# A change to a kernel

A Trainium2 kernel in raw Bass. Each change is traced through the code before it is run; then its result is given, and at the end why.

## The inputs

From the reference program:

~~~python
kernel_name = 'mk_flamingo_gated_d1_seqx_r2_9a1a53'
~~~

The reference program's inputs, by name, type and shape:

~~~text
x: float32 [8, 512, 512]
ctx_1024: float32 [8, 512, 512]
g_xattn: float32 [1]
g_ffn: float32 [1]
L0_xattn_w_sim: float32 [1536]
L0_xattn_b_sim: float32 [1]
L0_xattn_W_qv: float32 [2048, 512]
L0_xattn_b_qv: float32 [512]
L0_ffn_Wq: float32 [512, 512]
L0_ffn_Wk: float32 [512, 512]
L0_ffn_Ws: float32 [512, 40]
L0_ffn_Wd: float32 [512, 40]
L0_ffn_Wv: float32 [5, 512, 64]
L0_ffn_Wo: float32 [5, 64, 512]
~~~

## The kernel

This version passes the check below. Parts that the changes do not touch are left out, as marked.

~~~python
from contextlib import ExitStack
from dataclasses import dataclass
import concourse.bass as bass
from concourse import mybir
F32 = mybir.dt.float32
F32R = mybir.dt.float32r
I32 = mybir.dt.int32
BF16 = mybir.dt.bfloat16
ALU = mybir.AluOpType
ACT = mybir.ActivationFunctionType
AX_X = mybir.AxisListType.X
P = 128
EPS = 1e-5
PASSES = ((0, 0), (0, 1), (1, 0))
def mean_rstd(dve, part, stats, size, mean, work, rstd, done, count):
    both, diff, var, guess = work[:, 0:2], work[:, 2], work[:, 3], work[:, 4]
    def written(n):
        dve.wait_ge(done, count + n)
    if part == 0:
        by_kind = stats.rearrange("p t k -> p k t")
        dve.tensor_tensor(both, by_kind[:, 1:3], by_kind[:, 4:6], ALU.add).then_inc(done, 1)
        dve.tensor_tensor(diff, by_kind[:, 1], by_kind[:, 4], ALU.subtract).then_inc(done, 1)
# ... lines 23 to 45 left out
ROOT_PARTS = 14
ROOT_STEPS = 17
@dataclass
class Both:
    ident: object
    x1_norm: object
    x1_stats: object
# ... lines 53 to 75 left out
def cross_attention(nc, block, both, x, ctx, ctx_t, g_xattn, w_sim, w_sim_cols, b_sim, w_qv, b_qv, x1, w_vsd, wq, wk):
    B, T, D = x.shape
    NT, ND = T // P, D // P
    assert NT == ND == 4
    with ExitStack() as mem:
        def sb(name, shape, dt=F32):
            return mem.enter_context(nc.sbuf_tensor(name, shape, dt))
        def sem(name):
            return mem.enter_context(nc.semaphore(name))
        ident, x1_norm, x1_stats = both.ident, both.x1_norm, both.x1_stats
        stage, spare, x_sb, tmp = both.stage, both.spare, both.x_sb, both.tmp
        ones = sb("ones", [P, P])
# ... lines 88 to 126 left out
        ps_f = mem.enter_context(nc.psum_tensor("ps_f", [P, 2, D], F32))
        ps_s = mem.enter_context(nc.psum_tensor("ps_s", [P, 2, T], F32))
        ps_h = mem.enter_context(nc.psum_tensor("ps_h", [P, 2, T], F32))
        ps_t = mem.enter_context(nc.psum_tensor("ps_t", [P, 4, P], F32))
        ps_b = mem.enter_context(nc.psum_tensor("ps_b", [P, T], F32))
        cols_loaded = sem("cols_loaded")
        dots_loaded = sem("dots_loaded")
# ... lines 134 to 159 left out
        ew1_biased = sem("ew1_biased")
# ... lines 161 to 193 left out
        def of(dram, b):
            return dram[bass.ds(b, 1)].rearrange("o p t d -> (o p) t d")
        def cast_hi(act, pair, k, operand):
            return act.activation(pair[:, 0, k, :], operand[:, k, :], ACT.Copy)
        def take_lo(eng, pair, k, operand):
            return eng.tensor_tensor(pair[:, 1, k, :], operand[:, k, :], pair[:, 0, k, :].bitcast(F32), ALU.subtract)
        def stage_loaded(eng, b, t, use):
            eng.wait_ge(slot_loaded[t], b * (3 * 16) + use * 16 - 16)
        def first_x_loaded(eng, t):
            eng.wait_ge(slot_loaded[t], 16)
        def ctx_source(eng, b, t, first):
            if first:
                eng.wait_ge(c0_loaded[t], 16)
                return weh_raw
            stage_loaded(eng, b, t, 2)
            return stage
        def ctx_t_source(eng, b, k, first):
            if first:
                eng.wait_ge(ct0_loaded[k], 16)
                return x_sb
            stage_loaded(eng, b, k, 1)
            return stage
        e_sb = stage
        wh_raw, weh_raw = we_raw, wc_raw
        @block.sync
        def _(sp):
            def load_x(b, first=False, second=False):
                for t in range(NT):
                    if second:
                        sp.wait_ge(et_ps, t + 1)
                    elif not first:
                        sp.wait_ge(c_lo, b * NT - NT + t + 1)
                    sp.dma_start(stage[:, t, :], of(x_dram, b)[:, t, :]).then_inc(slot_loaded[t], 16)
            def load_ctx_t(b):
                for k in range(ND):
                    sp.wait_ge(et_ps, b * NT + k + 1)
                    sp.wait_ge(ew1_ready, b * NT + k + 1)
                    sp.dma_start(stage[:, k, :], of(ct_dram, b)[:, k, :]).then_inc(slot_loaded[k], 16)
            def load_ctx(b):
                for t in range(NT):
                    sp.wait_ge(ct_lo, b * ND + t + 1)
                    sp.dma_start(stage[:, t, :], of(c_dram, b)[:, t, :]).then_inc(slot_loaded[t], 16)
            def load_first_ctx_t():
                for k in range(ND):
                    sp.dma_start(x_sb[:, k, :], of(ct_dram, 0)[:, k, :]).then_inc(ct0_loaded[k], 16)
            def load_first_ctx():
                for t in range(NT):
                    sp.dma_start(weh_raw[:, t, :], of(c_dram, 0)[:, t, :]).then_inc(c0_loaded[t], 16)
            def load_residual(b):
                sp.dma_start(x_sb[:], of(x_dram, b)).then_inc(res_loaded, 16)
            def store(b, t):
                sp.wait_ge(x1_ready, b * NT + t + 1)
                sp.dma_start(of(x1_dram, b)[:, t, :], x_sb[:, t, :]).then_inc(x1_stored, 16)
            def next_loads(b, more):
                load_ctx_t(b + 1)
                load_ctx(b + 1)
                for t in range(NT - 2):
                    store(b, t)
                if more:
                    load_x(b + 2)
                for t in range(NT - 2, NT):
                    store(b, t)
                sp.wait_ge(x1_stored, (b + 1) * NT * 16)
                sp.wait_ge(x1_stats_done, (b + 1) * NT)
                load_residual(b + 1)
            load_x(0, True)
            sp.dma_start(w_cols[:], w_sim_cols).then_inc(cols_loaded, 16)
            load_first_ctx_t()
            sp.dma_start(w1_row[:], w_sim[0:D].partition_broadcast(P)).then_inc(dots_loaded, 16)
            sp.dma_start(bsim_col[:], b_sim.partition_broadcast(P)).then_inc(dots_loaded, 16)
            load_first_ctx()
            sp.dma_start(gate_raw[:], g_xattn.partition_broadcast(P)).then_inc(bias_loaded, 16)
            sp.dma_start(bias_row[:], b_qv.partition_broadcast(P)).then_inc(bias_loaded, 16)
            sp.dma_start(wh_raw[:], w_blocks[1]).then_inc(wh_loaded, 16)
            load_x(1, second=True)
            sp.wait_ge(c_lo, NT)
            sp.dma_start(weh_raw[:], w_blocks[2]).then_inc(weh_loaded, 16)
            sp.wait_ge(ct_lo, ND)
            load_residual(0)
            sp.wait_ge(w_lo, ND)
            sp.dma_start(we_raw[:], w_blocks[0]).then_inc(wraw_loaded, 16)
            sp.wait_ge(w_lo, 2 * ND)
            sp.dma_start(wc_raw[:], w_blocks[3]).then_inc(wraw_loaded, 16)
            with sp.Fori(0, B - 2) as b:
                next_loads(b, True)
            next_loads(B - 2, False)
            sp.wait_ge(c_lo, B * NT)
            sp.dma_start(stage[:], of(x1_dram, 0)).then_inc(ahead_loaded, 16)
            sp.wait_ge(wec_ready, B * ND)
            sp.dma_start(we_raw[:, :, 0:w_vsd.shape[1]], w_vsd.rearrange("(k p) n -> p k n", p=P)).then_inc(both.wx_loaded, 16)
            sp.dma_start(wc_raw[:], wq.rearrange("(k p) n -> p k n", p=P)).then_inc(both.wq_loaded, 16)
            sp.wait_ge(wec_lo, B * ND)
            sp.dma_start(tmp[:], wk.rearrange("(k p) n -> p k n", p=P)).then_inc(both.wk_loaded, 16)
            for t in range(NT):
                store(B - 1, t)
        @block.gpsimd
        def _(pool):
            pool.memset(ident[:], 0.0).then_inc(ident_ready, 1)
            pool.memset(ones[:], 1.0).then_inc(ident_ready, 1)
            pool.wait_ge(ident_ready, 2)
            pool.affine_select(out=ident[:], in_=ident[:], compare_op=ALU.not_equal, fill=1.0, base=0,
                               pattern=[[-1, P]], channel_multiplier=1).then_inc(ident_ready, 1)
            def ctx_lo(b, first=False):
                for t in range(NT):
                    pool.wait_ge(c_hi, b * NT + t + 1)
                    take_lo(pool, c_2, t, weh_raw if first else stage).then_inc(c_lo, 1)
            def weight_lo(pair, raw, before, tiles):
                for k in tiles:
                    pool.wait_ge(w_hi, before + k + 1)
                    take_lo(pool, pair, k, raw).then_inc(w_lo, 1)
            def row_lo(b, k):
                pool.wait_ge(et_hi, b * ND + k + 1)
                take_lo(pool, e_t2, k, e_t).then_inc(et_lo, 1)
            def rows_lo(b):
                for k in range(ND):
                    row_lo(b, k)
            def scaled_lo(b, k):
                pool.wait_ge(eh_hi, b * ND + k + 1)
                take_lo(pool, eh_t2, k, tmp).then_inc(eh_lo, 1)
            def rest(b):
                for k in range(ND):
                    scaled_lo(b, k)
                    if k:
                        add_bias(b, k - 1)
            def add_bias(b, t):
                if t == 0:
                    pool.wait_ge(bias_ready, 1)
                    pool.wait_ge(res_loaded, b * 16 + 16)
                pool.tensor_tensor(x_sb[:, t, :], x_sb[:, t, :], bias_row[:], ALU.add).then_inc(xb_ready, 1)
            pool.wait_ge(es_lo, NT - 1)
            ctx_lo(0, True)
            pool.wait_ge(newton, 2 * ROOT_STEPS)
            weight_lo(wh, wh_raw, 0, range(ND))
            weight_lo(weh, weh_raw, ND, range(ND))
            for k in range(ND):
                scaled_lo(0, k)
                row_lo(0, k)
            pool.wait_ge(wec_ready, ND)
            add_bias(0, 0)
            add_bias(0, 1)
            add_bias(0, 2)
            ctx_lo(1)
            add_bias(0, NT - 1)
            rows_lo(1)
            with pool.Fori(0, B - 2) as b:
                rest(b + 1)
                ctx_lo(b + 2)
                add_bias(b + 1, NT - 1)
                rows_lo(b + 2)
            rest(B - 1)
            add_bias(B - 1, NT - 1)
            for k in range(ND):
                pool.wait_ge(both.wq_hi, k + 1)
                take_lo(pool, c_t2, k, wc_raw).then_inc(both.wq_lo, 1)
        def turned_e(t):
            return ps_s[:, 0, :].rearrange("p (k t) -> p k t", k=ND) if t % 2 else ps_t[:]
        first_turned = [ps_t[:]] + [bank.rearrange("p (k t) -> p k t", k=ND)
                                    for bank in (ps_f[:, 0, :], ps_f[:, 1, :], ps_h[:, 0, :])]
        turned_y = [ps_h[:, 0, :], ps_s[:, 0, :], ps_s[:, 1, :], ps_t[:].rearrange("p k t -> p (k t)")]
        @block.scalar
        def _(act):
            def copy_e(b, t, first=False):
                act.wait_ge(et_ps, b * NT + t + 1)
                act.activation(e_t[:, :, t * P:(t + 1) * P], first_turned[t] if first else turned_e(t),
                               ACT.Copy).then_inc(et_copied, 1)
            def first_scaled_hi(t):
                cols = slice(t * P, (t + 1) * P)
                act.wait_ge(es_ready, t + 1)
                act.activation(es_t2[:, 0, :, cols], tmp[:, :, cols], ACT.Copy).then_inc(es_hi, 1)
            def ctx_t_hi(b, k, first):
                cast_hi(act, c_t2, k, ctx_t_source(act, b, k, first)).then_inc(ct_hi, 1)
            def scaled_e_hi(b, k):
                act.wait_ge(es_ready, b * ND + k + 1)
                act.activation(es_t2[:, 0, k, :], tmp[:, k, :], ACT.Copy).then_inc(es_hi, 1)
            def ctx_hi(b, first, tiles=range(NT)):
                for t in tiles:
                    cast_hi(act, c_2, t, ctx_source(act, b, t, first)).then_inc(c_hi, 1)
            def weights_hi(pair, raw, loaded, tiles):
                act.wait_ge(loaded, 16)
                for k in tiles:
                    cast_hi(act, pair, k, raw).then_inc(w_hi, 1)
            def rows_hi(b, tiles):
                for k in tiles:
                    act.activation(e_t2[:, 0, k, :], e_t[:, k, :], ACT.Copy).then_inc(et_hi, 1)
            def softmax_exp(b, t):
                act.wait_ge(nmax_ready, b * NT + t + 1)
                if t >= 2:
                    act.wait_ge(at_ps, b * NT + t - 1)
                act.activation(a_sb[:, t % 2, :], ps_s[:, t % 2, :], ACT.Exp, bias=nmax[:, t:t + 1],
                               accum_out=den[:, t:t + 1]).then_inc(a_exp, 1)
            def probs_hi(b, t):
                act.wait_ge(at_ps, b * NT + t + 1)
                act.activation(a_t2[:, 0, :, t * P:(t + 1) * P], ps_t[:], ACT.Copy).then_inc(at_hi, 1)
            def normalise(b, t):
                act.wait_ge(rden_ready, b * NT + t + 1)
                act.activation(a_sb[:, t % 2, :], a_sb[:, t % 2, :], ACT.Copy, scale=rden[:, t:t + 1]).then_inc(a_ready, 1)
            def softmax(b):
                for t in range(NT + 1):
                    if t < NT:
                        softmax_exp(b, t)
                    if t:
                        probs_hi(b, t - 1)
            def attended(b, first, more):
                if not first:
                    act.wait_ge(feat_ps, b * NT)
                    rows_hi(b, range(ND))
                for k in range(ND):
                    act.wait_ge(ht_ps, b * ND + k + 1)
                    act.activation(h_t2[:, 0, k, :], ps_h[:, k % 2, :], ACT.Copy).then_inc(ht_hi, 1)
                    if k == int(first):
                        act.wait_ge(b_dve, b * 6 + 4)
                        act.activation(bexp[:], mtot[:], ACT.Exp, bias=ngmax[:, 0:1],
                                       accum_out=bsum[:, 0:1]).then_inc(bexp_ready, 1)
                    act.wait_ge(eh_ready, b * ND + k + 1)
                    act.activation(eh_t2[:, 0, k, :], tmp[:, k, :], ACT.Copy).then_inc(eh_hi, 1)
                for k in range(ND):
                    act.wait_ge(wec_ready, b * ND + k + 1)
                    act.activation(wec[:, 0, k, :], tmp[:, k, :], ACT.Copy).then_inc(wec_hi, 1)
                    if more and k in (1, 2):
                        if k == 1:
                            act.wait_ge(hc_ready, b * ND + ND)
                            act.wait_ge(et_lo, b * ND + ND)
                        copy_e(b + 1, k - 1)
            def front(b):
                for t in range(2, NT):
                    copy_e(b, t)
                for k in range(ND):
                    ctx_t_hi(b, k, False)
                    scaled_e_hi(b, k)
                ctx_hi(b, False)
            def first_softmax():
                for k in range(ND):
                    ctx_t_hi(0, k, True)
                first_scaled_hi(0)
                copy_e(0, 0, True)
                ctx_hi(0, True, (0, 1))
                first_scaled_hi(1)
                copy_e(0, 1, True)
                softmax_exp(0, 0)
                first_scaled_hi(2)
                normalise(0, 0)
                copy_e(0, 2, True)
                softmax_exp(0, 1)
                probs_hi(0, 0)
                first_scaled_hi(3)
                normalise(0, 1)
                copy_e(0, 3, True)
                probs_hi(0, 1)
                softmax_exp(0, 2)
                normalise(0, 2)
                ctx_hi(0, True, (2, 3))
                probs_hi(0, 2)
                softmax_exp(0, 3)
                normalise(0, 3)
                probs_hi(0, 3)
                weights_hi(wh, wh_raw, wh_loaded, range(ND))
                rows_hi(0, range(ND))
                act.wait_ge(bias_loaded, 2 * 16)
                act.activation(gate[:], gate_raw[:], ACT.Tanh).then_inc(gate_ready, 1)
                act.wait_ge(gate_ready, 1)
                act.activation(bias_row[:], bias_row[:], ACT.Copy, scale=gate[:, 0:1]).then_inc(bias_ready, 1)
                weights_hi(weh, weh_raw, weh_loaded, range(ND))
            first_softmax()
            attended(0, True, True)
            with act.Fori(0, B - 2) as b:
                front(b + 1)
                softmax(b + 1)
                attended(b + 1, False, True)
            front(B - 1)
            softmax(B - 1)
            attended(B - 1, False, False)
            act.wait_ge(ahead_loaded, 16)
# ... lines 466 to 482 left out
        def _(dve):
            def row_stats(b, t, first=False):
                if first:
                    first_x_loaded(dve, t)
                else:
                    stage_loaded(dve, b, t, 0)
                dve.bn_stats(stats[:, t, :], stage[:, t, :]).then_inc(stats_done, 1)
            def root(b, part):
                if part == 0:
                    dve.wait_ge(stats_done, b * NT + NT)
                mean_rstd(dve, part, stats[:], D, mean[:], work[:], rstd[:], newton, b * ROOT_STEPS)
            def normalise_x(b, t):
                if t == 0:
                    dve.wait_ge(newton, b * ROOT_STEPS + ROOT_STEPS)
                dve.tensor_scalar(e_sb[:, t, :], e_sb[:, t, :], mean[:, t:t + 1], rstd[:, t:t + 1],
                                  ALU.subtract, ALU.mult).then_inc(e_ready, 1)
            def row_dot(b, t):
                dve.wait_ge(e_ready, b * NT + t + 1)
                if t >= 2:
                    dve.wait_ge(ew1_ready, b * NT + t - 1)
                dve.tensor_tensor_reduce(out=junk[:, t % 2, :], in0=e_sb[:, t, :], in1=w1_row[:], scale=1.0,
                                         scalar=0.0, op0=ALU.mult, op1=ALU.add,
                                         accum_out=ew1[:, t:t + 1]).then_inc(ew1_ready, 1)
            def ctx_t_lo(b, k, first):
                dve.wait_ge(ct_hi, b * ND + k + 1)
                take_lo(dve, c_t2, k, x_sb if first else stage).then_inc(ct_lo, 1)
            def scaled_e(b, k):
                dve.wait_ge(wec_lo, b * ND - ND + k + 1)
                dve.tensor_scalar(tmp[:, k, :], e_t[:, k, :], w3_col[:, k:k + 1], w2_col[:, k:k + 1],
                                  ALU.mult, ALU.add).then_inc(es_ready, 1)
            def scaled_e_lo(b, k):
                dve.wait_ge(es_hi, b * ND + k + 1)
                take_lo(dve, es_t2, k, tmp).then_inc(es_lo, 1)
            def first_scaled(t):
                dve.wait_ge(et_ps, t + 1)
                if t == 0:
                    dve.wait_ge(cols_loaded, 16)
                for k in range(ND):
                    last = dve.tensor_scalar(tmp[:, k, t * P:(t + 1) * P], first_turned[t][:, k, :], w3_col[:, k:k + 1],
                                             w2_col[:, k:k + 1], ALU.mult, ALU.add)
                last.then_inc(es_ready, 1)
            def first_scaled_lo(t):
                cols = slice(t * P, (t + 1) * P)
                dve.wait_ge(es_ready, t + 1)
                dve.wait_ge(es_hi, t + 1)
                dve.tensor_tensor(es_t2[:, 1, :, cols], tmp[:, :, cols], es_t2[:, 0, :, cols].bitcast(F32),
                                  ALU.subtract).then_inc(es_lo, 1)
            def row_dots(b):
                for t in range(NT):
                    row_dot(b, t)
                bias_dots(b)
            def first_dots():
                dve.wait_ge(ew1_ready, NT)
                dve.wait_ge(dots_loaded, 2 * 16)
                dve.tensor_scalar(ew1[:], ps_b[:, 0:NT], bsim_col[:, 0:1], None, ALU.add).then_inc(ew1_biased, 1)
            def bias_dots(b):
                dve.wait_ge(ew1_ready, b * NT + NT)
                dve.tensor_scalar(ew1[:], ew1[:], bsim_col[:, 0:1], None, ALU.add).then_inc(ew1_biased, 1)
# ... lines 541 to 554 left out
            def row_max(b, t):
                dve.wait_ge(s_ready, b * NT + t + 1)
                dve.tensor_reduce(nmax[:, t:t + 1], ps_s[:, t % 2, :], AX_X, ALU.max, negate=True).then_inc(
                    nmax_ready, 1)
            def invert(b, t):
                dve.wait_ge(a_exp, b * NT + t + 1)
                dve.reciprocal(rden[:, t:t + 1], den[:, t:t + 1]).then_inc(rden_ready, 1)
            def normalise(b, t):
                invert(b, t)
                dve.wait_ge(rden_ready, b * NT + t + 1)
                dve.tensor_scalar(a_sb[:, t % 2, :], a_sb[:, t % 2, :], rden[:, t:t + 1], None,
                                  ALU.mult).then_inc(a_ready, 1)
            def probs_lo(b, t):
                dve.wait_ge(at_hi, b * NT + t + 1)
                dve.tensor_tensor(a_t2[:, 1, :, t * P:(t + 1) * P], ps_t[:],
                                  a_t2[:, 0, :, t * P:(t + 1) * P].bitcast(F32), ALU.subtract).then_inc(at_lo, 1)
            def row_totals(b):
                dve.wait_ge(nmax_ready, b * NT + NT)
                dve.wait_ge(ew1_biased, b + 1)
                dve.scalar_tensor_tensor(mtot[:], nmax[:], -1.0, ew1[:], ALU.mult, ALU.add).then_inc(b_dve, 1)
            def row_totals_max(b):
                dve.wait_ge(b_dve, b * 6 + 1)
                dve.reduce_max(pmax[:], mtot[:], AX_X).then_inc(b_dve, 1)
# ... lines 578 to 610 left out
                    root(1, part)
                probs_lo(0, 3)
                first_dots()
                row_totals(0)
                row_totals_max(0)
                for part in range(5, ROOT_PARTS):
                    root(1, part)
            def softmax(b, more):
                stats_after = {0: (0, 1), 1: (2, 3)}
                root_after = {2: range(7), 3: range(7, ROOT_PARTS)}
                row_max(b, 0)
                row_max(b, 1)
                for t in range(NT):
                    normalise(b, t)
                    if 2 <= t + 1 < NT:
                        row_max(b, t + 1)
                    if t == NT - 1:
                        row_totals(b)
                    if more:
                        for t_next in stats_after.get(t, ()):
                            row_stats(b + 1, t_next)
                        for part in root_after.get(t, ()):
                            root(b + 1, part)
                    probs_lo(b, t)
                    if t == 0:
                        residual(b - 1, 2)
                    if t == 1:
                        x1_row_stats(b - 1, 2)
                row_totals_max(b)
            def row_share(b, k):
                dve.tensor_tensor_reduce(out=junk[:, k % 2, :], in0=e_t[:, k, :], in1=ps_b[:], scale=1.0, scalar=0.0,
                                         op0=ALU.mult, op1=ALU.add, accum_out=hc[:, k:k + 1]).then_inc(hc_ready, 1)
            def attended(b, first, more):
                dve.wait_ge(b_pe, b * 4 + 1)
                dve.tensor_reduce(gmax[:], ps_b[0:1, 0:P], AX_X, ALU.max, negate=True).then_inc(b_dve, 1)
                if not first:
                    residual(b - 1, NT - 1)
                    x1_row_stats(b - 1, NT - 1)
                late = int(first)
                for k in range(ND):
                    if k == late:
                        dve.wait_ge(b_pe, b * 4 + 2)
                        dve.tensor_copy(ngmax[:], ps_b[:, 0:1]).then_inc(b_dve, 1)
                    elif k == 1 + late:
                        dve.wait_ge(b_pe, b * 4 + 3)
                        dve.reciprocal(rtot[:], ps_b[:, 0:1]).then_inc(b_dve, 1)
                        dve.wait_ge(b_dve, b * 6 + 5)
                        dve.tensor_scalar(batt[:], bexp[:], rtot[:, 0:1], None, ALU.mult).then_inc(b_dve, 1)
                    dve.wait_ge(ht_hi, b * ND + k + 1)
                    dve.tensor_tensor(h_t2[:, 1, k, :], ps_h[:, k % 2, :], h_t2[:, 0, k, :].bitcast(F32),
                                      ALU.subtract).then_inc(ht_lo, 1)
                    dve.tensor_tensor(tmp[:, k, :], ps_h[:, k % 2, :], e_t[:, k, :], ALU.mult).then_inc(eh_ready, 1)
                    if more and k < ND - 1:
                        normalise_x(b + 1, k)
                    if k == ND - 2 + late:
                        dve.wait_ge(b_pe, b * 4 + 4)
                        row_share(b, 0)
                for k in range(1, ND):
                    if k >= 2:
                        dve.wait_ge(hc_ready, b * ND + k - 1)
                    row_share(b, k)
                if more:
                    normalise_x(b + 1, ND - 1)
                dve.wait_ge(wraw_loaded, 2 * 16)
                for k in range(ND + 1):
                    if k < ND:
                        dve.wait_ge(hc_ready, b * ND + k + 1)
                        dve.wait_ge(eh_lo, b * ND + k + 1)
                        dve.scalar_tensor_tensor(tmp[:, k, :], wc_raw[:, k, :], hc[:, k:k + 1], we_raw[:, k, :],
                                                 ALU.mult, ALU.add).then_inc(wec_ready, 1)
                    if k:
                        dve.wait_ge(wec_hi, b * ND + k)
                        take_lo(dve, wec, k - 1, tmp).then_inc(wec_lo, 1)
                if not first:
                    keep_stats(b - 1)
                    dve.wait_ge(all_stats_done, b)
            def residual(b, t):
                dve.wait_ge(xb_ready, b * NT + t + 1)
                dve.wait_ge(feat_ps, b * NT + t + 1)
                dve.scalar_tensor_tensor(x_sb[:, t, :], ps_f[:, t % 2, :], gate[:, 0:1], x_sb[:, t, :],
                                         ALU.mult, ALU.add).then_inc(x1_ready, 1)
            def x1_row_stats(b, t):
                dve.wait_ge(x1_ready, b * NT + t + 1)
                dve.bn_stats(x1_stats[:, t, :], x_sb[:, t, :]).then_inc(x1_stats_done, 1)
            def keep_stats(b):
                dve.wait_ge(x1_stats_done, b * NT + NT)
                dve.tensor_scalar(all_stats[:, bass.ds(b * NT, NT), :], x1_stats[:], 1.0, None,
                                  ALU.mult).then_inc(all_stats_done, 1)
            for t in range(NT):
                row_stats(0, t, True)
            for part in range(ROOT_PARTS):
                root(0, part)
            first_softmax()
            attended(0, True, True)
            with dve.Fori(0, B - 2) as b:
                front(b + 1)
                softmax(b + 1, True)
                attended(b + 1, False, True)
            front(B - 1)
            softmax(B - 1, False)
            attended(B - 1, False, False)
            before = slice(0, (B - 1) * NT)
            for part in range(ROOT_PARTS):
                mean_rstd(dve, part, all_stats[:], D, all_mean[:], all_work[:], x1_norm[:, 0, before], x1_newton, 0)
            dve.wait_ge(x1_newton, ROOT_STEPS)
            dve.scalar_tensor_tensor(x1_norm[:, 1, before], all_mean[:], -1.0, x1_norm[:, 0, before], ALU.mult,
                                     ALU.mult).then_inc(x1_newton, 1)
            for t in range(NT):
                residual(B - 1, t)
                x1_row_stats(B - 1, t)
                if t == 1:
                    for k in range(ND):
                        dve.wait_ge(both.wx_hi, k + 1)
                        dve.tensor_tensor(c_2[:, 1, k, 0:w_vsd.shape[1]], we_raw[:, k, 0:w_vsd.shape[1]],
                                          c_2[:, 0, k, 0:w_vsd.shape[1]].bitcast(F32), ALU.subtract).then_inc(both.wx_lo, 1)
                    for t_next in range(NT):
                        cols = slice(t_next * P, (t_next + 1) * P)
                        dve.wait_ge(both.yt_hi, t_next + 1)
                        dve.tensor_tensor(es_t2[:, 1, :, cols], turned_y[t_next].rearrange("p (k t) -> p k t", k=ND),
                                          es_t2[:, 0, :, cols].bitcast(F32), ALU.subtract).then_inc(both.yt_lo, 1)
        @block.tensor
        def _(pe):
            pe.wait_ge(ident_ready, 3)
            def product(out, left, right, start, stop, ready=None):
                n = 0
                for k in range(ND):
                    if ready:
                        ready(k)
                    for l, r in PASSES:
                        n += 1
                        last = pe.matmul(out, left(l, k), right(r, k), start=start and n == 1,
                                         stop=stop and n == ND * len(PASSES))
                return last
            def fill(times):
                for _ in range(times):
                    pe.transpose(ps_b[:, 0:P], ident[:], ident[:])
            def turn_e(b, t, first=False):
                pe.wait_ge(e_ready, b * NT + t + 1)
                if t >= 2 and not first:
                    pe.wait_ge(et_copied, b * NT + t - 1)
                turned = first_turned[t] if first else turned_e(t)
                for k in range(ND):
                    last = pe.transpose(turned[:, k, :], e_sb[:, t, k * P:(k + 1) * P], ident[:])
                last.then_inc(et_ps, 1)
            def first_dots(t):
                pe.wait_ge(et_copied, t + 1)
                for k in range(ND):
                    last = pe.matmul(ps_b[:, t:t + 1], e_t[:, k, t * P:(t + 1) * P], w1_col[:, k:k + 1], start=k == 0,
                                     stop=k == ND - 1)
                last.then_inc(ew1_ready, 1)
            def scores(b, t, first=False):
                def ready(k):
                    if not first:
                        pe.wait_ge(es_lo, b * ND + k + 1)
                    pe.wait_ge(ct_lo, b * ND + k + 1)
                if first:
                    pe.wait_ge(es_lo, t + 1)
                if t >= 2:
                    pe.wait_ge(a_exp, b * NT + t - 1)
                product(ps_s[:, t % 2, :], lambda l, k: es_t2[:, l, k, t * P:(t + 1) * P],
                        lambda r, k: c_t2[:, r, k, :], True, True, ready if t == 0 else None).then_inc(s_ready, 1)
            def turn_a(b, t, first):
                pe.wait_ge(a_ready, b * NT + t + 1)
                if first:
                    pe.wait_ge(et_copied, t + 1)
                elif t == 0:
                    pe.wait_ge(et_copied, b * NT + NT)
                if t:
                    pe.wait_ge(at_lo, b * NT + t)
                for k in range(NT):
                    last = pe.transpose(ps_t[:, k, :], a_sb[:, t % 2, k * P:(k + 1) * P], ident[:])
                last.then_inc(at_ps, 1)
            def attend(b, k):
                if k == 0:
                    pe.wait_ge(at_lo, b * NT + NT)
                    pe.wait_ge(c_lo, b * NT + NT)
                if k >= 2:
                    pe.wait_ge(eh_ready, b * ND + k - 1)
                product(ps_h[:, k % 2, :], lambda l, j: c_2[:, l, j, k * P:(k + 1) * P],
                        lambda r, j: a_t2[:, r, j, :], True, True).then_inc(ht_ps, 1)
            def row_weights(b, step):
                if step == 0:
                    pe.wait_ge(b_dve, b * 6 + 2)
                    pe.transpose(ps_b[0:1, 0:P], pmax[:], ident[:]).then_inc(b_pe, 1)
                elif step == 1:
                    pe.wait_ge(b_dve, b * 6 + 3)
                    pe.matmul(ps_b[:, 0:1], ones[0:1, :], gmax[:], start=True, stop=True).then_inc(b_pe, 1)
                elif step == 2:
                    pe.wait_ge(bexp_ready, b + 1)
                    pe.matmul(ps_b[:, 0:1], ones[:], bsum[:], start=True, stop=True).then_inc(b_pe, 1)
                else:
                    pe.wait_ge(b_dve, b * 6 + 6)
                    for t in range(NT):
                        last = pe.matmul(ps_b[:, t * P:(t + 1) * P], batt[:, t:t + 1].broadcast_to([P, P]), ident[:],
                                         start=True, stop=True)
                    last.then_inc(b_pe, 1)
            def feats(b, t, part):
                out = ps_f[:, t % 2, :]
                cols = slice(t * P, (t + 1) * P)
                if part == 0:
                    if t >= 2:
                        pe.wait_ge(x1_ready, b * NT + t - 1)
                    pe.wait_ge(w_lo, ND)
                    product(out, lambda l, k: h_t2[:, l, k, cols], lambda r, k: wh[:, r, k, :], True, False,
                            lambda k: pe.wait_ge(ht_lo, b * ND + k + 1))
                elif part == 1:
                    pe.wait_ge(w_lo, 2 * ND)
                    product(out, lambda l, k: eh_t2[:, l, k, cols], lambda r, k: weh[:, r, k, :], False, False,
                            lambda k: pe.wait_ge(eh_lo, b * ND + k + 1))
                else:
                    pe.wait_ge(wec_lo, b * ND + ND)
                    pe.wait_ge(et_lo, b * ND + ND)
                    product(out, lambda l, k: e_t2[:, l, k, cols], lambda r, k: wec[:, r, k, :], False,
                            True).then_inc(feat_ps, 1)
            def turn_y(t):
                pe.wait_ge(both.y_act, t + 1)
                if t == 0:
                    pe.wait_ge(eh_ready, B * ND)
                for k in range(ND):
                    last = pe.transpose(turned_y[t][:, k * P:(k + 1) * P], stage[:, t, k * P:(k + 1) * P], ident[:])
                last.then_inc(both.yt_ps, 1)
            LAST_FEATS = [(2, 2), (3, 0), (3, 1), (3, 2)]
            def first_feats(b, more, first=False):
                for k in range(ND):
                    if not first:
                        row_weights(b, k)
                    attend(b, k)
                    if first:
                        row_weights(b, k)
                for n, (t, part) in enumerate([(0, 0), (1, 0), (0, 1), (1, 1), (0, 2), (1, 2)]):
                    feats(b, t, part)
                    if more:
                        for t_next in {0: (0,), 1: (1,), 2: (2, 3)}.get(n, ()):
                            turn_e(b + 1, t_next)
                for part in range(2):
                    feats(b, 2, part)
                    if not more:
                        turn_y(2 * part)
                        turn_y(2 * part + 1)
            def softmax(b, first):
                scores(b, 0, first)
                if first:
                    turn_e(0, 2, True)
                    turn_e(0, 3, True)
                for t in range(NT):
                    if t + 1 < NT:
                        scores(b, t + 1, first)
                    if not first and t != 1:
                        feats(b - 1, *LAST_FEATS[max(t - 1, 0)])
                    if first and t == 0:
                        first_dots(0)
                    if first and t == NT - 1:
                        first_dots(1)
                        first_dots(2)
                    turn_a(b, t, first)
                if first:
                    first_dots(NT - 1)
                else:
                    feats(b - 1, *LAST_FEATS[-1])
            pe.wait_ge(stats_done, 3)
            fill(18)
            turn_e(0, 0, True)
            turn_e(0, 1, True)
            fill(12)
            softmax(0, True)
            first_feats(0, True, True)
            softmax(1, False)
            with pe.Fori(1, B - 1) as b:
                first_feats(b, True)
                softmax(b + 1, False)
            first_feats(B - 1, False)
            for t, part in LAST_FEATS:
                feats(B - 1, t, part)
def expert_attention(nc, block, both, x1, g_ffn, wk, wo, out):
    B, T, D = x1.shape
    NT, ND = T // P, D // P
    H, DH = 8, 64
    NV = wo.shape[0]
    E = NV // DH
    NL = H * E
    NX = NV + 2 * NL
    PAIRS = H // 2
    KZ = -(-NV // P)
    SCALE = float(DH) ** -0.5
    assert NT == ND == 4 and 2 * DH == P and H * DH == D
    LAST = KZ - 1
    HALF = NV - LAST * P
    assert 2 * HALF == P
    STEPS = H * NT
    BANKS = 4
    PAIR = 2 * NT
    ROUNDS = STEPS // BANKS
    SCORES, BEFORE, TURNS, BEHIND, AFTER = range(5)
    PLACES = range(5)
    def head_tile(n):
        return n // PAIR * 2 + n % 2, n % PAIR // 2
    AT = {}
    for t in range(NT):
        AT["turn_y", t] = ((-3, BEHIND), (-3, BEHIND), (-2, BEFORE), (-2, BEFORE))[t]
        AT["experts", t] = ((-2, BEFORE), (-2, BEHIND), (-2, BEHIND), (0, BEFORE))[t]
        AT["result", t] = ((12, BEFORE), (12, BEFORE), (12, BEHIND), (12, BEHIND))[t]
    for p in range(PAIRS):
        AT["q", p] = ((-1, BEFORE), (0, BEHIND), (2, BEFORE), (3, BEFORE))[p]
        AT["k", p] = ((-1, BEFORE), (1, BEFORE), (2, BEHIND), (5, BEFORE))[p]
        AT["values", p] = ((3, AFTER), (5, AFTER), (7, BEHIND), (9, BEHIND))[p]
        AT["turn_o", p] = ((4, AFTER), (6, AFTER), (8, AFTER), (10, BEFORE))[p]
    for k in range(KZ):
        AT["turn_z", k] = (11, BEHIND)
    OUT_AT = (4, 6, 8, 10)
    COEFFICIENTS_AT = (3, 5, 7, 8)
    PRODUCTS_AT = (5, 7, 9, 10)
    LAST_SUMS_AT = (10, 11)
    NORMALISE_AT = -3
    COPY_LAST_AT = 11
    CUT = 5
    assert all(CUT - ROUNDS <= n < CUT + ROUNDS for n, place in AT.values())
    def units_at(n, *places):
        return [what for what, at in AT.items() if at[0] == n and at[1] in places]
    RING = 3
    ORDER = [what for n in range(CUT, CUT + ROUNDS) for place in PLACES
             for what in units_at(n, place) + units_at(n - ROUNDS, place) if what[0] != "values"]
    AHEAD = [what for what in ORDER if AT[what][0] < CUT]
    assert len(ORDER) % RING == 0
    def bank_of(what):
        return ORDER.index(what) % RING
    with ExitStack() as mem:
        def sb(name, shape, dt=F32):
            return mem.enter_context(nc.sbuf_tensor(name, shape, dt))
        def sem(name):
            return mem.enter_context(nc.semaphore(name + "_2"))
        ident, x1_norm, x1_stats, stage, spare = both.ident, both.x1_norm, both.x1_stats, both.stage, both.spare
        gate = sb("gate_2", [P, 1])
        gate_raw = sb("gate_raw_2", [P, 1])
        wq2 = both.c_t2
        wk2 = sb("wk2", [P, 2, ND, D], F32R)
        wx2 = both.c_2[:, :, :, 0:NX]
        wo2 = sb("wo2", [P, 2, KZ, D], F32R)
        y_t2 = both.es_t2
        q2 = sb("q2", [P, 2, 2, T], F32R)
        k2 = sb("k2", [P, 2, 2, T], F32R)
        xv = sb("xv", [P, NT, E, DH])
        logits = sb("logits", [P, 2, E, NT * H])
        beaten = sb("beaten", [P, 2, E, E, NT * H], BF16)
        halves = sb("halves", [P, 2 * E, 2, NT * H], BF16)
        pick = sb("pick", [P, 2, E, NT, H])
        sig = sb("sig", [P, E, NT * H])
        coef = sb("coef", [P, H, NT, E])
        v_acc = spare[:, 0].rearrange("p q (t a k) -> p q t a k", t=NT, a=2)
        probs = both.tmp
        pt = sb("pt", [P, 4, NT, T])
        x_res, (o_t, v_tmp) = both.x_sb, (spare[:, 1, i, :] for i in range(2))
        v_tmp = v_tmp.rearrange("p (t a k) -> p t a k", t=NT, a=2)
        z_all = sb("z", [P, NT, KZ * P])
        z = z_all[:, :, 0:NV]
        z_tmp = sb("z_tmp", [P, 2, NT, E, DH])
        z_t2 = sb("z_t2", [P, 2, KZ, T], F32R)
        norm = sb("norm", [P, 2, NT])
        last_mean = sb("last_mean", [P, NT])
        last_work = sb("last_work", [P, 5, NT])
        nmax = sb("nmax_2", [P, STEPS])
        den = sb("den_2", [P, H, NT])
        rden = sb("rden_2", [P, H, NT])
        ps_s = mem.enter_context(nc.psum_tensor("ps_s_2", [P, BANKS, T], F32))
        ps_o = mem.enter_context(nc.psum_tensor("ps_o_2", [P, T], F32))
        ps_r = mem.enter_context(nc.psum_tensor("ps_r_2", [P, RING, D], F32))
        gate_loaded = sem("gate_loaded")
        cleared = sem("cleared")
        gate_ready = sem("gate_ready")
        x1_loaded = sem("x1_loaded")
        xres_loaded = sem("xres_loaded")
        out_stored = sem("out_stored")
        wo_loaded = [sem(f"wo_loaded{k}") for k in range(KZ)]
        w_hi = {name: sem(name + "_hi") for name in ("wk", "wo")}
        w_lo = {"wx": both.wx_lo, "wq": both.wq_lo, **{name: sem(name + "_lo") for name in ("wk", "wo")}}
        y_act, yt_ps, yt_hi, yt_lo = both.y_act, both.yt_ps, both.yt_hi, both.yt_lo
        norm_ready = sem("norm_ready")
        last_newton = sem("last_newton")
        ex_ps = sem("ex_ps")
        xv_ready = sem("xv_ready")
        logits_ready = sem("logits_ready")
        compared = sem("compared")
        gates = sem("gates")
        sig_exp = sem("sig_exp")
        pick_ready = sem("pick_ready")
        mask_ready = sem("mask_ready")
        q_ps = sem("q_ps")
        q_hi = sem("q_hi")
        q_lo = sem("q_lo")
        k_ps = sem("k_ps")
        k_hi = sem("k_hi")
        k_lo = sem("k_lo")
        v_steps = sem("v_steps")
        s_ready = sem("s_ready")
# ... lines 1004 to 1024 left out
        WEIGHT_TILES = [(name, k) for name in ("wk", "wo") for k in range(KZ if name == "wo" else ND)]
        def of(dram, b):
            return dram[bass.ds(b, 1)].rearrange("o p t d -> (o p) t d")
        def own_rows(name, half, k):
            return slice(0, HALF if (name, half, k) == ("wo", 1, LAST) else P)
        def weight_tile(name, half, k):
            return weights[name][own_rows(name, half, k), half, k, :]
        wo_raw = z_tmp[:].rearrange("p a t e k -> p (a t e k)")[:, 0:KZ * D].rearrange("p (k n) -> p k n", k=KZ)
        raw = {"wk": probs, "wo": wo_raw}
        def passing(name, half, k):
            return raw[name][own_rows(name, half, k), k, :]
        SPLIT_AT = {"wk": CUT - ROUNDS, "wo": CUT - ROUNDS + 1}
        WO_LO_AT = SPLIT_AT["wo"] + 1
        def first_end(eng):
            eng.wait_ge(both.feat_ps, B * NT)
            eng.wait_ge(both.x1_ready, B * NT)
        def take_weight_lo(eng, name, k):
            eng.wait_ge(w_hi[name], k + 1)
            eng.tensor_tensor(weight_tile(name, 1, k), passing(name, 1, k),
                              weights[name][own_rows(name, 1, k), 0, k, :].bitcast(F32),
                              ALU.subtract).then_inc(w_lo[name], 1)
        def head_rows(a):
            return slice(a * DH, a * DH + DH)
        COMPARISONS, GATES = 2 * (E - 1), 5
        V_STEPS = 2 * E - 1
        POOL_SUMS, LAST_PAIR = H - 3, PAIRS - 1
        @block.sync
        def _(sp):
            def load_x1(b):
                sp.dma_start(stage[:], of(x1_dram, b)).then_inc(x1_loaded, 16)
            def load_residual(b):
                sp.dma_start(x_res[:], of(x1_dram, b)).then_inc(xres_loaded, 16)
            def store(b):
                for t in range(NT):
                    sp.wait_ge(out_ready, NT + b * NT + t + 1)
                    sp.dma_start(of(out_dram, b)[:, t, :], x_res[:, t, :]).then_inc(out_stored, 16)
            def steady(b, more):
                if more:
                    sp.wait_ge(yt_ps, b * NT + 2 * NT)
                    load_x1(b + 2)
                store(b)
                sp.wait_ge(out_stored, (b + 1) * NT * 16)
                load_residual(b + 1)
# ... lines 1068 to 1111 left out
            def mix_sums(b, p):
                for h in (2 * p, 2 * p + 1):
                    if h:
                        pool.wait_ge(z_dve, b * H + h + 1)
                        if h >= 2:
                            pool.wait_ge(z_pool, b * POOL_SUMS + h - 1)
                        zv = z.rearrange("p t (e k) -> p t e k", e=E)
                        pool.tensor_tensor(zv, zv, z_tmp[:, h % 2], ALU.add).then_inc(z_pool, 1)
            def rest(b, first=False):
                for p in range(1, PAIRS):
                    mix_values(b, p, first)
                for p in range(LAST_PAIR - 1):
                    mix_sums(b, p)
# ... lines 1125 to 1133 left out
            def take_weights(name):
                for k in range(weights[name].shape[2]):
                    if name == "wo":
                        act.wait_ge(wo_loaded[k], 32 if k == LAST else 16)
                    elif k == 0:
                        act.wait_ge(both.wk_loaded, 16)
                    act.activation(weight_tile(name, 0, k), passing(name, 0, k), ACT.Copy).then_inc(w_hi[name], 1)
            def normalise(b, tiles):
                act.wait_ge(norm_ready, b)
                act.wait_ge(x1_loaded, b * 16)
                for t in tiles:
                    act.activation(stage[:, t, :], stage[:, t, :], ACT.Identity, bias=norm[:, 1, t:t + 1],
                                   scale=norm[:, 0, t:t + 1]).then_inc(y_act, 1)
            def scores_exp(b, n, first):
                act.wait_ge(nmax_ready, b * STEPS + n + 1)
                if n >= BANKS or not first:
                    act.wait_ge(pt_ps, b * STEPS + n - BANKS + 1)
                h, t = head_tile(n)
                act.activation(probs[:, n % BANKS, :], ps_s[:, n % BANKS, :], ACT.Exp, bias=nmax[:, n:n + 1],
                               accum_out=den[:, h, t:t + 1]).then_inc(p_exp, 1)
            def probs_copy(b, n, first):
                h, t = head_tile(n)
                act.wait_ge(pt_ps, b * STEPS + n + 1)
                if t == 0 and (h >= 4 or not first):
                    act.wait_ge(o_ps, b * PAIRS + h // 2 - 1)
                act.activation(pt[:, h % 4, :, t * P:(t + 1) * P],
                               ps_s[:, n % BANKS, :].rearrange("p (k t) -> p k t", k=NT), ACT.Copy).then_inc(pt_ready, 1)
            def out_copy(b, p, first):
                act.wait_ge(o_ps, b * PAIRS + p + 1)
                if p or not first:
                    act.wait_ge(to_ps, b * PAIRS + p)
                act.activation(o_t[:], ps_o[:], ACT.Copy).then_inc(o_ready, 1)
# ... lines 1166 to 1192 left out
            def copy_last(b):
                act.wait_ge(z_ready, b * 2 + 2)
                act.activation(z_all[:, :, NV:KZ * P], z_all[:, :, NV - HALF:NV], ACT.Copy).then_inc(z_copied, 1)
# ... lines 1196 to 1219 left out
            def units_hi(b, units, first):
                for name, i in units:
                    if name != "values" and not (first and name == "turn_y"):
                        part_hi(b, name, i, first)
# ... lines 1224 to 1243 left out
            def last_norm(part):
                last = slice((B - 1) * NT, B * NT)
                if part < ROOT_PARTS:
                    mean_rstd(dve, part, x1_stats[:], D, last_mean[:], last_work[:], x1_norm[:, 0, last], last_newton, 0)
                else:
                    dve.wait_ge(last_newton, ROOT_STEPS)
                    dve.scalar_tensor_tensor(x1_norm[:, 1, last], last_mean[:], -1.0, x1_norm[:, 0, last], ALU.mult,
                                             ALU.mult).then_inc(last_newton, 1)
            def take_norm(b):
                dve.wait_ge(last_newton, ROOT_STEPS + 1)
                dve.wait_ge(y_act, b * NT)
                dve.tensor_scalar(norm[:], x1_norm[:, :, bass.ds(b * NT, NT)], 1.0, None, ALU.mult).then_inc(norm_ready, 1)
            def row_max(b, n):
                dve.wait_ge(s_ready, b * STEPS + n + 1)
                dve.tensor_reduce(nmax[:, n:n + 1], ps_s[:, n % BANKS, :], AX_X, ALU.max, negate=True).then_inc(nmax_ready, 1)
# ... lines 1259 to 1270 left out
            def mix_sum(b, h):
                dve.wait_ge(z_dve, b * H + h + 1)
                if h == 2 * LAST_PAIR:
                    dve.wait_ge(z_pool, (b + 1) * POOL_SUMS)
                else:
                    dve.wait_ge(z_ready, b * 2 + 1)
                zv = z.rearrange("p t (e k) -> p t e k", e=E)
                dve.tensor_tensor(zv, zv, z_tmp[:, h % 2], ALU.add).then_inc(z_ready, 1)
            def row_sums(b, p):
                dve.wait_ge(p_exp, b * STEPS + PAIR * p + PAIR)
                heads = slice(2 * p, 2 * p + 2)
                dve.reciprocal(rden[:, heads, :], den[:, heads, :]).then_inc(rden_ready, 1)
            def coefficients(b, p):
                heads = slice(2 * p, 2 * p + 2)
                dve.wait_ge(rden_ready, b * PAIRS + p + 1)
                if p == 0:
                    dve.wait_ge(mask_ready, b + 1)
                dve.tensor_tensor(coef[:, heads], pick[:, 1, :, :, heads].rearrange("p e t h -> p h t e"),
                                  rden[:, heads, :].unsqueeze(3).broadcast_to([P, 2, NT, E]),
                                  ALU.mult).then_inc(coef_ready, 1)
# ... lines 1291 to 1335 left out
            def count_values(b):
                dve.tensor_scalar(sig[:], sig[:], 1.0, None, ALU.add).then_inc(gates, 1)
            def invert(b):
                dve.wait_ge(gates, b * GATES + 4)
                dve.reciprocal(sig[:], sig[:]).then_inc(gates, 1)
# ... lines 1341 to 1383 left out
            def units_lo(b, units, first):
                for name, i in units:
                    if name != "values" and not (first and name == "turn_y"):
                        part_lo(b, name, i)
# ... lines 1388 to 1407 left out
        def _(pe):
# ... lines 1409 to 1438 left out
            def shared(b, name, n, first, last):
# ... lines 1440 to 1446 left out
                if name == "turn_y":
                    pe.wait_ge(y_act, b * NT + n + 1)
                    for k in range(ND):
                        end = pe.transpose(ps[:, k * P:(k + 1) * P], stage[:, n, k * P:(k + 1) * P], ident[:])
                    end.then_inc(yt_ps, 1)
                elif name in "qk":
# ... lines 1453 to 1470 left out
                elif name == "turn_o":
                    pe.wait_ge(o_ready, b * PAIRS + n + 1)
                    for t in range(NT):
                        end = pe.transpose(ps[:, t * P:(t + 1) * P], o_t[:, t * P:(t + 1) * P], ident[:])
                    end.then_inc(to_ps, 1)
                elif name == "turn_z":
# ... lines 1477 to 1480 left out
                    for t in range(NT):
                        end = pe.transpose(ps[:, t * P:(t + 1) * P], z_all[:, t, n * P:(n + 1) * P], ident[:])
                    end.then_inc(zt_ps, 1)
                else:
# ... lines 1485 to 1507 left out
            def turn_probs(b, n):
                pe.wait_ge(p_exp, b * STEPS + n + 1)
                for k in range(NT):
                    end = pe.transpose(ps_s[:, n % BANKS, k * P:(k + 1) * P], probs[:, n % BANKS, k * P:(k + 1) * P],
                                       ident[:])
                end.then_inc(pt_ps, 1)
            def values(b, p, first):
# ... lines 1515 to 1544 left out
def program(nc, x, ctx, ctx_t, g_xattn, g_ffn, w_sim, w_sim_cols, b_sim, w_qv, b_qv, wq, wk, w_vsd, wo, x1, out):
    B, T, D = x.shape
    NT, ND = T // P, D // P
    with ExitStack() as mem:
        def sb(name, shape, dt=F32):
            return mem.enter_context(nc.sbuf_tensor(name, shape, dt))
        def sem(name):
            return mem.enter_context(nc.semaphore(name))
        both = Both(
            ident=sb("ident", [P, P]), x1_norm=sb("x1_norm", [P, 2, B * NT]), x1_stats=sb("x1_stats", [P, NT, 6]),
            x_sb=sb("x_sb", [P, NT, D]), stage=sb("stage", [P, NT, D]), spare=sb("spare", [P, 2, ND, D]),
            tmp=sb("tmp", [P, ND, T]), c_t2=sb("c_t2", [P, 2, ND, T], F32R), c_2=sb("c_2", [P, 2, NT, D], F32R),
# ... lines 1557 to 1564 left out
def kernel(x, ctx_1024, g_xattn, g_ffn, L0_xattn_w_sim, L0_xattn_b_sim, L0_xattn_W_qv, L0_xattn_b_qv,
# ... lines 1566 to 1571 left out
    D = x.shape[2]
# ... lines 1573 to 1591 left out
    for name, a in arrays.items():
        a = np.ascontiguousarray(a)
        feed[f"in_{name}"] = a
        args[name] = nc.dram_tensor(f"in_{name}", a.shape, mybir.dt.from_np(a.dtype), kind="ExternalInput").ap()
    out = nc.dram_tensor("out_dram", x.shape, F32, kind="ExternalOutput").ap()
    x1 = nc.dram_tensor("x1_dram", x.shape, F32, kind="Internal").ap()
# ... lines 1598 to 1601 left out
~~~

## The check

Each version is built for the chip and then run in the instruction-level simulator with its race detector on. The run must end, and the outputs must be finite and agree with the reference within bounds. A version can fail by a data race, a semaphore race, a deadlock, NaN or inf, wrong values, a read of memory that it has not written, or a refusal by the build. The simulator fills memory that was never written with NaN and refuses most reads of bytes that still belong to an earlier tile.

## Change 1, to the kernel above

~~~diff
--- before.py
+++ after.py
@@ -327,6 +327,7 @@
             weight_lo(weh, weh_raw, ND, range(ND))
             for k in range(ND):
                 scaled_lo(0, k)
+            for k in range(ND):
                 row_lo(0, k)
             pool.wait_ge(wec_ready, ND)
             add_bias(0, 0)
@@ -743,7 +744,7 @@
                 return last
             def fill(times):
                 for _ in range(times):
-                    pe.transpose(ps_b[:, 0:P], ident[:], ident[:])
+                    pe.transpose(ps_b[:, P:2 * P], ident[:], ident[:])
             def turn_e(b, t, first=False):
                 pe.wait_ge(e_ready, b * NT + t + 1)
                 if t >= 2 and not first:
@@ -860,10 +861,14 @@
                     if first and t == 0:
                         first_dots(0)
                     if first and t == NT - 1:
+                        fill(3)
                         first_dots(1)
+                        fill(3)
                         first_dots(2)
+                        fill(3)
                     turn_a(b, t, first)
                 if first:
+                    fill(6)
                     first_dots(NT - 1)
                 else:
                     feats(b - 1, *LAST_FEATS[-1])
~~~

### Trace

1. The diff, hunk by hunk.
   - Pool, batch 0: one loop of `scaled_lo(0, k)` and `row_lo(0, k)` becomes two loops. It touches `tmp`, `eh_t2`, `e_t`, `e_t2`, `eh_hi`, `eh_lo`, `et_hi`, `et_lo`.
   - PE `fill`: the output moves from `ps_b[:, 0:P]` to `ps_b[:, P:2 * P]`.
   - PE `softmax`, first only: `fill(3)` before `first_dots(1)`, before `first_dots(2)` and after it, and `fill(6)` before `first_dots(3)`. It touches `ps_b` and `ident`, and no semaphore.

2. Could the Pool split deadlock? The new order is eh 0,1,2,3, then et 0,1,2,3. `scaled_lo(0, 3)` needs `eh_hi` 4. ACT gives that in `attended(0)` after `ht_ps` 4, `b_dve` 4 (at k = 1) and `eh_ready` 4. DVE gives `eh_ready` after `ht_hi`, plus `b_pe` 2, 3 and 4. PE gives `ht_ps` and `b_pe` from `attend` and `row_weights`, which wait on `at_lo`, `c_lo`, `eh_ready`, `b_dve` and `bexp_ready`. None of these waits names `et_lo`.

3. Who does wait on `et_lo`? ACT does at k = 1 of the `wec` loop (`b * ND + ND` = 4), and PE does in `feats` part 2. For ACT to get past k = 1, Pool must finish its second loop. `rows_hi(0, ...)` ran on ACT before `attended`, so `et_hi` is already 4. Pool's `wait_ge(wec_ready, ND)` comes after both loops. PE's `turn_e(1, 2)` needs `et_copied` 5, hence `copy_e(1, 0)` and `et_lo` 4. It follows `feats(0, 0, 1)`, which needs `eh_lo` only. There is no cycle.

4. Did a reader rely on `eh_lo` to imply an earlier `row_lo`? `eh_lo` k + 1 used to imply `et_lo` k. DVE uses `eh_lo` before overwriting `tmp[:, k, :]`, and `row_lo` does not read `tmp`. `e_t` is overwritten by `copy_e(1, 0)`, behind the explicit `act.wait_ge(et_lo, b * ND + ND)`. `e_t2[:, 0]` is overwritten by `rows_hi(1)`, behind `feat_ps` 4, whose products waited on `et_lo` 4. Each printed user has its own wait. The allocations of `e_t` and `e_t2` are left out, so aliasing is not judged.

5. Are the counts still meaningful? `eh_lo` goes 1 to 4 in k order, as `feats` part 1 and DVE expect. `et_lo` is only awaited at full multiples of 4. Pool remains the sole source of both in the printed Pool code, so no wait can be met by a different increment.

6. Is the new `fill` output legal? `ps_b` is `[P, T]` fp32 with T = 512, so 2 KiB and one bank. Columns 128 to 255 are inside it. The source `ident` is SBUF and fp32, and PE waited on `ident_ready` 3 at its start.

7. Does a fill break an accumulation? By the Trainium skill's PSUM page, a starting write clears written-bits, not data, over the bank and its quadrants. `first_dots(t)` opens with `start=k == 0` and closes at k = 3. PE program order is dots(0), ..., fill(3), dots(1), fill(3), dots(2), fill(3), `turn_a(0, 3)`, fill(6), dots(3). No fill sits between k = 0 and k = 3 of a group. Column 0 holds its value when column 1's group begins, since a starting write clears bits, not data, and dots(1) writes only column 1. Columns 0 to 3 are never written by a fill now; with the old destination, these fills would have overwritten finished dots.

8. Does another engine touch the bank during a fill? The printed first reader is DVE `first_dots`, `ps_b[:, 0:NT]`, behind `ew1_ready` 4. That fourth increment is on the last matmul of dots(3), after fill(6). The skill's tensor engine page says matmuls start and complete in program order, so every fill has landed by then. Part of DVE's `first_softmax` is left out; its printed tail reads `ps_b` only through this call.
   PE's next write to `ps_b` is `row_weights(0, 0)` behind `b_dve` 2. DVE gives `b_dve` 1 from `row_totals(0)`, after its `first_dots`, so the read precedes the write as before.

9. Is any `ps_b` byte now read unwritten, since fill no longer covers columns 0 to 127? The dots write columns 0 to 3 before they are read. `gmax` reads `ps_b[0:1, 0:P]`, written by the step 0 transpose, awaited through `b_pe` 1. Steps 1 and 2 write column 0 before `ngmax` and `rtot` read it. Step 3 writes all 512 columns before `row_share` reads them. Nothing depended on the old fill values.

10. Do the fills stall anything? They carry no wait and no increment. `turn_a(0, 3)` is merely later, and its `a_ready`, `et_copied` and `at_lo` waits are untouched. Fill-to-fill overwrites are on one engine in order, as in `fill(18)`.

11. Weighing: no fault was found. The riskiest new access is fill(6) into the bank where three dots already lie and a fourth follows. Disjoint columns together with `dve.wait_ge(ew1_ready, NT)` close it. The Pool reorder is closed by ACT's wait for `et_lo` 4. The expected result is a pass, with the unprinted DVE and allocation lines as the remaining doubt.

Verdict before the run: it passes the check (chance of passing: 94 in 100).

### Result

The version passed the check. It also gave the right result on a Trainium2 chip.

## Why change 1 passed

A near version failed with a data race:

~~~text
PsumBankConflict: PSUM bank conflict (core 0): DVE READ(ps_b) and the earlier PE WRITE(ps_b) both use PSUM bank 7, partitions 0-31, and nothing orders them: the earlier instruction is PE instruction #142 and engine DVE is only synchronized with PE instructions through #138.
Prior Instruction I-1624 :  PE Matmult out=[dt.float32@ps_b_set:[[512, 128], [1, 128]]] in=[dt.float32@ident_set:[[128, 128], [1, 128]], dt.float32@ident_set:[[128, 128], [1, 128]]] start_tensor_calc=True stop_tensor_calc=True is_transpose=True tile_size=(128, 128) tile_position=(0, 0) 
[cut]
~~~

From that version to this one:

~~~diff
--- before.py
+++ after.py
@@ -745,5 +745,5 @@
             def fill(times):
                 for _ in range(times):
-                    pe.transpose(ps_b[:, 0:P], ident[:], ident[:])
+                    pe.transpose(ps_b[:, P:2 * P], ident[:], ident[:])
             def turn_e(b, t, first=False):
                 pe.wait_ge(e_ready, b * NT + t + 1)
@@ -869,7 +869,6 @@
                     turn_a(b, t, first)
                 if first:
-                    fill(3)
+                    fill(6)
                     first_dots(NT - 1)
-                    fill(4)
                 else:
                     feats(b - 1, *LAST_FEATS[-1])
~~~

The easiest place to break is bank sharing in batch 0. PE's fills and the four dot groups share the bank of `ps_b`, and DVE then reads `ps_b[:, 0:NT]`.

Here `fill(6)` stands before `first_dots(NT - 1)`. The last matmul of that group gives the fourth `ew1_ready`, and DVE waits with `dve.wait_ge(ew1_ready, NT)`. By the Trainium skill's tensor engine page, matmuls complete in program order, so that count covers every fill. PE's next write to `ps_b`, in `row_weights`, waits for `b_dve` 2, which comes after the read. Fills write columns 128 to 255, so the finished dots in columns 0 to 3 survive.

The near version had `fill(4)` after `first_dots(NT - 1)`. Those four transposes follow the last increment that DVE awaits. The message fits: DVE is synchronized through PE #138, and the conflicting write is #142, four later, a transpose of `ident`. The reader is likely DVE's `first_dots`; the message names only the engine and `ps_b`.

The message states the rule: both use bank 7, partitions 0-31, and nothing orders them. The PSUM page (`memories/02-psum.md`) agrees that disjoint columns of one bank still collide.

The Pool split holds because ACT waits for `et_lo` 4 before `copy_e(1, 0)`, and no wait on the way to `eh_hi` 4 names `et_lo`.

The trace in hindsight. The forecast was right. Step 8 decided it: every fill precedes the increment DVE awaits, and the next PE write waits for the read. Step 7 covers the columns.

Step 2 is false in one place: "DVE gives `eh_ready` after `ht_hi`, plus `b_pe` 2, 3 and 4". With `late` = 1, `eh_ready` 4 needs `b_pe` 1, 2 and 3. The wait for `b_pe` 4 follows it, at k = 3. Step 3 is false where it says `feats(0, 0, 1)` "needs `eh_lo` only": part 1 also waits for `w_lo` 8, which Pool gives before both loops. The absence of a cycle stands.

Step 11 credits "Disjoint columns together with" the wait. Columns protect only the values; the wait settles the bank conflict.

Steps 4 and 8 left allocations and part of DVE's `first_softmax` open. The pass shows no fault from them in the simulator, and the separate chip run gave the right result.

To carry over. When filler transposes are added to a PSUM bank that another engine reads, check that each is issued before the PE matmul or transpose whose increment the reader awaits, or waits for the read, and that none sits inside a group; separate columns protect the values of finished groups but not the bank.
